# A change to a kernel

A Trainium2 kernel in raw Bass. Each change is traced through the code before it is run; then its result is given, and at the end why.

## The inputs

From the reference program:

~~~python
kernel_name = 'mk_prb_d2_jaxref_r8_5c1fb0'
~~~

The reference program's inputs, by name, type and shape:

~~~text
L0_attn_x: float32 [16, 256, 128]
L0_attn_q_w: float32 [128, 128]
L0_attn_q_b: float32 [128]
L0_attn_k_w: float32 [128, 128]
L0_attn_k_b: float32 [128]
L0_attn_v_w: float32 [128, 128]
L0_attn_v_b: float32 [128]
L0_attn_out_w: float32 [128, 128]
L0_attn_out_b: float32 [128]
L0_attn_proj: float32 [32, 8]
L0_attn_gamma: float32 [128]
L0_attn_beta: float32 [128]
L0_ffn_wqkv: float32 [2, 128, 1536]
L0_ffn_q_scale: float32 [2, 64]
L0_ffn_k_scale: float32 [2, 64]
L0_ffn_wo: float32 [2, 512, 128]
L0_ffn_ln_g: float32 [2, 128]
L0_ffn_ln_b: float32 [2, 128]
L0_ffn_w1: float32 [2, 128, 682]
L0_ffn_b1: float32 [2, 682]
L0_ffn_w2: float32 [2, 341, 128]
L0_ffn_b2: float32 [2, 128]
L1_attn_Wk: float32 [128, 128]
L1_attn_bk: float32 [128]
L1_attn_Wq: float32 [128, 128]
L1_attn_bq: float32 [128]
L1_attn_Wv: float32 [128, 128]
L1_attn_bv: float32 [128]
L1_attn_Wo: float32 [128, 128]
L1_attn_bo: float32 [128]
L1_ffn_Wr: float32 [128, 8]
L1_ffn_rb: float32 [8]
L1_ffn_W1: float32 [8, 128, 256]
L1_ffn_W2: float32 [8, 256, 128]
L1_ffn_W3: float32 [8, 128, 256]
L1_ffn_Ws1: float32 [128, 256]
L1_ffn_Ws2: float32 [256, 128]
L1_ffn_Ws3: float32 [128, 256]
~~~

## The kernel

This version passes the check below. Parts that the changes do not touch are left out, as marked.

~~~python
from contextlib import ExitStack
import numpy as np
import concourse.bass as bass
from concourse import mybir
ALU = mybir.AluOpType
ACT = mybir.ActivationFunctionType
AX = mybir.AxisListType
F32 = mybir.dt.float32
BF16 = mybir.dt.bfloat16
I32 = mybir.dt.int32
P = 128
BATCHES, SEQ, D = 16, 256, 128
G = 2
T = G * SEQ
TT = T // P
TURNS = BATCHES // G
FH, FD, FM = 16, 8, 32
LH, LD, WIN, DEPTH = 8, 64, 64, 2
INNER = LH * LD
# ... lines 20 to 22 left out
EX, EH = 8, 256
# ... lines 24 to 27 left out
COUNTS = {
    "xnT_ps": 1, "favor_qk_ps": 2, "favor_map_ps": 8, "favor_v_ps": 1, "favor_score_ps": 32,
    "favor_pv": 8, "favor_den": 2, "favor_out_ps": 1,
    "loc_raw_ps": 16, "loc_ss_ps": 4, "loc_sum_ps": 2, "loc_rT_ps": 2, "loc_rb_ps": 8, "loc_v_ps": 8,
# ... lines 32 to 38 stand in the diff
    "loc_sq": 16, "loc_ss": 2, "loc_rT": 2, "loc_v": 8, "loc_nmT": 4, "loc_p": 32,
    "glu_h": 4, "glu_sq": 2, "glu_gain": 1, "glu_gate": 6,
# ... lines 41 to 44 left out
    "loc_rec": 8, "loc_o": 8, "loc_x": 4, "loc_lo": 4, "glu_lo": 1,
    "glu_cen": 1, "glu_var": 2, "glu_rs": 2, "glu_hn": 1, "glu_gs": 3, "glu_as": 3, "glu_hid": 6, "glu_x": 1,
    "x1": 1, "xn2": 1, "att_v": 1, "att_rec": 2, "att_mx": 32, "att_nm": 1, "att_o": 2, "route_l": 1, "route_w": 1,
# ... lines 48 to 52 left out
LOADS = {
    "first": ("ident", "cols"),
    "gated": ("w1", "b1", "center"),
    "favor": ("fw", "aw", "block8", "projT"),
    "local": ("rotary", "wqkv0", "rows"),
    "tables": ("sumrow", "causal", "sumcol", "ident4", "headrow", "winmask", "nmrow", "bandmask", "den", "mean"),
    "rest": ("wo", "w2", "wqkv1", "wr", "rb", "pick", "rank", "mw3", "mw1", "mw2"),
}
def consts():
    f, b = np.float32, mybir.dt.np(BF16)
    p = np.arange(P)
    c = {}
    c["ident"] = np.eye(P, dtype=f)
    c["ident4"] = np.tile(np.eye(P), (1, 4)).astype(b)
    c["block8"] = ((p[:, None] % 32) // FD == p[None, :] // FM).astype(f)
    tri = (p[:, None] <= p[None, :]).astype(f)
    c["causal"] = np.concatenate([tri, np.ones((P, P), f), tri], 1)
# ... lines 70 to 73 left out
    c["winmask"] = np.concatenate([np.where(o, 0, NEG) for o in (ok0, ok1)] * G, 1).astype(b)
    kk, qq = p[:, None], np.arange(192)[None, :]
    band = np.where((qq >= kk) & (qq <= kk + WIN), 0, NEG)
    c["bandmask"] = np.concatenate([band, band[:, :P]], 1).astype(b)
    nr = np.zeros((P, 2, P))
    for g in range(2):
        nr[p % 32 // 2 == g, g] = 1
    c["nmrow"] = nr.astype(b)
    ss = np.zeros((P, 2, 32))
    for g in range(2):
        ss[p, g, 4 * g + p // 32] = 1
    c["sumrow"] = ss.astype(f)
    sc = np.zeros((P, 16))
# ... lines 87 to 89 left out
    c["sumcol"] = sc.astype(f)
    hs = np.zeros((16, 4, P))
# ... lines 92 to 94 left out
    c["headrow"] = np.tile(hs, (3, 1, 1)).astype(b)
    c["ones2"] = np.ones((2, AH * T // 2), b)
# ... lines 97 to 102 stand in the diff
    c["rank"] = np.tile(EX - np.arange(EX, dtype=f), (P, 1))
    half = np.arange(0, LD, 2, dtype=f)
    inv = (f(1) / f(10000.0) ** (half / f(LD))).astype(f)
    t = np.arange(SEQ, dtype=f)
    fr = (t[:, None] * inv[None]).astype(f)
    base = (half + f(0.4 * LD)) / f(1.4 * LD)
    sc = (base[None] ** ((t - SEQ // 2) / f(WIN // 2))[:, None]).astype(f)
    tabs = [np.cos(fr) * sc * f(8), np.sin(fr) * sc * f(8), np.cos(fr) / sc, np.sin(fr) / sc]
    c["rotary"] = np.stack([np.tile(x.T, (4, 1)) for x in tabs], 1).astype(f)
    return c
def build(nc, w, x, out):
    with ExitStack() as ctx:
        def sb(name, shape, dt=F32):
            return ctx.enter_context(nc.sbuf_tensor(name, shape, dt))
        bank = [ctx.enter_context(nc.psum_tensor(f"bank{i}", [P, 512], F32)) for i in range(8)]
        sem = {n: ctx.enter_context(nc.semaphore(n)) for n in COUNTS}
# ... lines 119 to 125 left out
        W = {}
# ... lines 127 to 138 left out
        w1s = W["w1"]
        b1s = sb("b1s", [P, DEPTH * 6])
# ... lines 141 to 146 stand in the diff
        mv = sb("mv", [P, TT, 2])
        st_in = sb("st_in", [P, TT, 6])
# ... lines 149 to 152 left out
        hT = sb("hT", [P, G, SEQ + 1])
# ... lines 154 to 160 left out
        ftm = sb("ftm", [P, TT, D])
        heads = sb("heads", [P, G, 2 * SEQ])
# ... lines 163 to 168 left out
        lv = sb("lv", [P, TT, INNER])
# ... lines 170 to 174 left out
        cen = sb("cen", [P, T])
        csq = lsq[:, 0, :]
# ... lines 177 to 196 left out
        xw = [cen[:], xB[:]]
# ... lines 198 to 203 left out
        rsm = sb("rsm", [P, 8, TT])
        silu = sb("silu", [P, 2, T])
# ... lines 206 to 219 stand in the diff
                   "loc_sT": "quad", "loc_wo": "quad", "loc_den": "norm", "final": "acc",
                   "route_T": "seven", "moe_g": "seven", "moe_w": "seven", "moe_u": "seven", "att_max": "seven",
                   "att_nmT": "seven", "favor_qk": "seven", "favor_v": "spare", "att_v": "acc", "att_sT": "five", "loc_pv": "norm", "loc_nmT": "rows", "favor_out": "norm"}
        turns_of = {n: 0 for n in RINGS}
# ... lines 224 to 230 stand in the diff
            last_in[i] = (freed_by, count, ahead, last_in[i] if i in last_in else None)
        def favor_jobs(*slot):
            if slot in FAVOR_AT:
                quad = FAVOR_AT[slot]
                if quad % 4 == 0:
                    job("favor_pv", quad // 4, "favor_att", quad // 4 + 1)
                for n in range(4 * quad, 4 * quad + 4):
# ... lines 238 to 243 left out
                job("moe_u", n, "moe_h", n + 1)
        for l in range(DEPTH):
# ... lines 246 to 256 stand in the diff
            favor_jobs(l, "sums")
            job("loc_rT", l, "loc_rT", l + 1)
# ... lines 259 to 262 left out
            for g in range(2):
                for i in range(4):
                    job("loc_max", 8 * l + 4 * g + i, "loc_mx", 8 * l + 4 * g + (i if g == 0 else (i + 1) % 4) + 1)
# ... lines 266 to 280 left out
            if l == 0:
                favor_jobs(l, "mean")
                job("glu_mean", l, "glu_cen", l + 1)
                job("glu_var", l, "glu_var", l + 1)
                favor_jobs(l, "var")
                job("glu_rb", l, "glu_hn", l + 1)
                favor_jobs(l, "gain")
# ... lines 288 to 290 left out
            else:
                job("glu_cen", 0, "glu_sq", 2)
                for c in range(3):
# ... lines 294 to 296 left out
                        job("glu_var", 1, "glu_var", 2)
                    if c == 1:
# ... lines 299 to 311 stand in the diff
            for pair in MAX_AT[q][part] if q in MAX_AT else ():
                for i in (2 * pair, 2 * pair + 1):
# ... lines 314 to 341 left out
        def bank_of(name, k=0):
            return bank[AT[name, k][0]]
        def counters(eng, it):
            def now(name, count):
                return COUNTS[name] * (it + 1) + count
            def prior(name, count=None):
                return COUNTS[name] * it + (COUNTS[name] if count is None else count)
            def freed(name, k=0):
                i, before, ahead = AT[name, k]
                by, count, turn, held = before if before else last_in[i]
                if turn and before and it + 1 == TURNS and not ahead:
                    by, count, turn, held = held
                turn += it - ahead - (0 if before else 1)
                return sem[by], max(COUNTS[by] * (turn + 1) + count, 1)
# ... lines 356 to 359 left out
        def _(sp):
            sp.dma_start(x_in[:], x[0]).then_inc(x_in_sem, 16)
            for group, names in LOADS.items():
                for n in names:
                    if n in ("wqkv0", "wqkv1"):
                        l = ("wqkv0", "wqkv1").index(n)
                        sp.dma_start(W["wqkv"][:, l, :], w["wqkv"][:, l, :]).then_inc(loaded[group], 16)
# ... lines 367 to 398 left out
            sp.wait_ge(stored, 16 * (TURNS + 1))
        @block.gpsimd
        def _(pool):
            nc.gpsimd.memset(hT[:], 0.0).then_inc(started, 1)
# ... lines 403 to 411 left out
            for it in range(TURNS):
                now, prior, freed = counters(pool, it)
                def rotate(l):
                    for p, (qk, g) in enumerate(PAIRS):
                        m, c = 4 * l + p, 4 * qk + 2 * g
                        pool.wait_ge(sem["loc_c"], now("loc_c", 2 * m + 2))
                        nc.gpsimd.tensor_tensor(lc[:, c, :], lc[:, c, :], lsb[2 * (m % 2)],
                                                ALU.subtract).then_inc(sem["loc_rot"], 1)
# ... lines 420 to 428 left out
                for q in range(1, EX + 1):
                    pool.wait_ge(sem["moe_w"], now("moe_w", q))
                    if q >= 3:
                        pool.wait_ge(sem["moe_u_ps"], now("moe_u_ps", 2 * q - 2))
                    nc.gpsimd.tensor_tensor(xw[q % 2], xn2T[:], wide_w[q % 2], ALU.mult).then_inc(sem["moe_xw"], 1)
                    if q == 1:
                        pool.wait_ge(sem["att_part2"], now("att_part2", 1))
                        nc.gpsimd.tensor_tensor(parts[:, :, 2, :], arest, parts[:, :, 1, :],
                                                ALU.subtract).then_inc(sem["att_part3"], 1)
        @block.tensor
        def _(pe):
            mm = nc.tensor.matmul
            I = W["ident"]
# ... lines 442 to 477 left out
            def early_value(it, j):
                now, prior, freed = counters(pe, it)
                pe.wait_ge(sem["hT"], now("hT", 2))
                pe.wait_ge(*freed("loc_v", j))
                b, t = divmod(j, 2)
                mm(bank_of("loc_v", j)[:], hT[:, b, t * P:(t + 1) * P],
                   W["wqkv"][:, 0, 2 * INNER:3 * INNER], start=True, stop=True).then_inc(sem["loc_v_ps"], 1)
# ... lines 485 to 492 left out
            def att_project(it, b):
                now, prior, freed = counters(pe, it)
                pe.wait_ge(sem["att_o"], now("att_o", b + 1))
# ... lines 496 to 510 left out
            pe.wait_ge(sem["loc_v"], COUNTS["loc_v"] + EARLY)
# ... lines 512 to 517 left out
            pe.wait_ge(*arrived("tables"))
            for it in range(TURNS):
# ... lines 520 to 531 left out
                def favor_score(quad):
# ... lines 533 to 536 left out
                    for k in range(4):
                        pe.wait_ge(*freed("favor_score", 4 * quad + k))
# ... lines 539 to 546 left out
                def favor_pv(quad):
# ... lines 548 to 552 left out
                    pe.wait_ge(sem["favor_p"], now("favor_p", 4 * quad + 4))
# ... lines 554 to 560 left out
                def favor_den(b):
                    pe.wait_ge(sem["favor_sums"], now("favor_sums", b + 1))
                    mm(bank_of("favor_pv", b)[:], W["den"][:], heads[:, b, :], start=True, stop=True).then_inc(
# ... lines 564 to 580 left out
                for l in range(DEPTH):
                    h = hT[:, :, 0:SEQ]
                    pe.wait_ge(sem["hT"], now("hT", 2 + l))
                    if l:
                        pe.wait_ge(sem["glu_lo"], now("glu_lo", 1))
                    if it == 0 and l == 0:
                        pe.wait_ge(sem["xnT"], now("xnT", 1))
                        pe.wait_ge(sem["favor_qk"], now("favor_qk", 2))
                        pe.wait_ge(sem["loc_v"], now("loc_v", EARLY))
                    def sums(g):
# ... lines 591 to 593 left out
                        for qk in range(2):
                            for ab in range(2):
                                r0 = 64 * qk + 32 * ab
# ... lines 597 to 602 stand in the diff
                            pe.wait_ge(*freed("loc_raw", n))
                            mm(bank_of("loc_raw", n)[:], W["wqkv"][:, l, c * P:(c + 1) * P], h,
                               start=True, stop=True).then_inc(sem["loc_raw_ps"], 1)
                        if l == 0 and p % 2 == 0:
                            favor_map(p // 2)
# ... lines 608 to 625 stand in the diff
                        last = mm(bank_of("loc_sum", l)[:, j * 16:j * 16 + 16], lsq[:, 0, j * P:(j + 1) * P],
                                  W["sumcol"][:], start=True, stop=True)
                    last.then_inc(sem["loc_sum_ps"], 1)
                    values(3)
                    favor_heads(l, "sums")
# ... lines 631 to 633 left out
                    for j in range(TT):
                        last = nc.tensor.transpose(o[:, j * P:(j + 1) * P],
                                                   lr3[:, j, :, :].rearrange("p a h -> p (a h)"),
                                                   W["ident4"][:, 0:P])
# ... lines 638 to 640 left out
                    for p in range(4):
                        pe.wait_ge(*freed("loc_rb", 4 * l + p))
                        o = bank_of("loc_rb", 4 * l + p)
                        mm(o[:], W["headrow"][:, p, :], lrT[:], start=True, stop=True).then_inc(sem["loc_rb_ps"], 1)
                        favor_heads(l, "rb", p)
                    for g in range(2):
                        k = 8 * l + 4 * g
                        for i in range(4):
                            pe.wait_ge(*freed("loc_max", k + i))
# ... lines 650 to 703 left out
                    def loc_pv(k):
# ... lines 705 to 714 left out
                        pe.wait_ge(*freed("loc_pv", k))
                        pe.wait_ge(sem["loc_v"], now("loc_v", TT * (l + 1)))
# ... lines 717 to 723 left out
                        last.then_inc(sem["loc_pv"], 1)
                    for n in range(5):
# ... lines 726 to 734 left out
                        if n >= 1:
                            loc_pv(k - 1)
                    if it == 0 and l == 0:
                        pe.wait_ge(*arrived("rest"))
                    for b in range(G):
# ... lines 740 to 746 left out
                    if l == 0:
                        favor_heads(l, "mean")
                        pe.wait_ge(*freed("glu_mean", l))
# ... lines 750 to 756 stand in the diff
                        for j in range(TT):
                            last = mm(o[:, j:j + 1], csq[:, j * P:(j + 1) * P], W["mean"][:, 0:1], start=True, stop=True)
                        last.then_inc(sem["glu_var_ps"], 1)
                        favor_heads(l, "var")
# ... lines 761 to 763 left out
                        for j in range(TT):
                            last = mm(o[:, j * P:(j + 1) * P], rs[:, j:j + 1].broadcast_to([P, P]), I[:],
                                      start=True, stop=True)
                        last.then_inc(sem["glu_rb_ps"], 1)
                        favor_heads(l, "gain")
                        pe.wait_ge(sem["glu_hn"], now("glu_hn", l + 1))
                        for c, (r0, m) in enumerate(HC):
                            pe.wait_ge(*freed("glu_g", 3 * l + c))
                            o = bank_of("glu_g", 3 * l + c)
                            mm(o[0:m, :], w1s[:, l, HID + r0:HID + r0 + m], cen[:], start=True, stop=True).then_inc(sem["glu_g_ps"], 1)
                            pe.wait_ge(*freed("glu_a", 3 * l + c))
                            o = bank_of("glu_a", 3 * l + c)
                            mm(o[0:m, :], w1s[:, l, r0:r0 + m], cen[:], start=True, stop=True).then_inc(sem["glu_a_ps"], 1)
                    else:
                        pe.wait_ge(*freed("glu_cen"))
                        for b in range(G):
                            pe.wait_ge(sem["glu_h"], now("glu_h", 3 + b))
                            pe.wait_ge(sem["loc_lo"], now("loc_lo", 3 + b))
# ... lines 782 to 784 left out
                        for c, (r0, m) in enumerate(HC):
# ... lines 786 to 791 left out
                            if c == 0:
                                pe.wait_ge(*freed("glu_var", 1))
                                o = bank_of("glu_var", 1)
                                pe.wait_ge(sem["glu_sq"], now("glu_sq", 2))
# ... lines 796 to 813 left out
                    else:
                        for j in range(TT):
                            mm(o[:, j * P:(j + 1) * P], xB[:, j * P:(j + 1) * P], I[:], start=(j == 0), stop=False,
                               skip_group_check=True)
                        pe.wait_ge(sem["favor_done"], now("favor_done", 1))
                        for j in range(TT):
                            mm(o[:, j * P:(j + 1) * P], I[:], x1[:, j, :], start=False, stop=False, skip_group_check=True)
# ... lines 821 to 825 left out
                    last.then_inc(sem["glu_out_ps"], 1)
                    if l == 0:
# ... lines 828 to 834 stand in the diff
                transpose4(o, ftm, "xn2T_ps")
                pe.wait_ge(sem["xn2T"], now("xn2T", 1))
# ... lines 837 to 841 left out
                last.then_inc(sem["route_ps"], 1)
# ... lines 843 to 848 left out
                for j in range(TT):
                    last = mm(o[:, j * P:(j + 1) * P], xn2T[:, j * P:(j + 1) * P], W["aw"][:, 2, :],
# ... lines 851 to 857 stand in the diff
                        pe.wait_ge(*freed("moe_g", n))
                        mm(bank_of("moe_g", n)[:], W["mw3"][:, ORDER[q], i * P:(i + 1) * P], xn2T[:],
                           start=True, stop=True).then_inc(sem["moe_g_ps"], 1)
                def expert_weight(q):
                    pe.wait_ge(*freed("moe_w", q))
                    pe.wait_ge(sem["route_T"], now("route_T", 1))
                    mm(bank_of("moe_w", q)[:], W["pick"][:, ORDER[q]:ORDER[q] + 1].broadcast_to([3 * EX, P]), wT,
                       start=True, stop=True).then_inc(sem["moe_w_ps"], 1)
                def expert_unit(q):
                    if q:
                        pe.wait_ge(sem["moe_xw"], now("moe_xw", q))
                    for i in range(2):
                        n = 2 * q + i
                        pe.wait_ge(*freed("moe_u", n))
                        mm(bank_of("moe_u", n)[:], W["mw1"][:, ORDER[q], i * P:(i + 1) * P], xw[q % 2] if q else xn2T[:],
                           start=True, stop=True).then_inc(sem["moe_u_ps"], 1)
                def expert_out(q):
# ... lines 875 to 882 left out
                    last.then_inc(sem["moe_out_ps"], 1)
# ... lines 884 to 954 left out
                def att_pv(quad):
                    b, i = divmod(quad, 4)
                    if i == 0:
                        pe.wait_ge(*freed("att_pv", b))
                        pe.wait_ge(sem["att_v"], now("att_v", 1))
                    o = bank_of("att_pv", b)
                    pe.wait_ge(sem["att_p"], now("att_p", 4 * quad + 4))
                    side = i // 2 * SEQ
                    for kt in range(2):
                        for j in range(4):
                            last = mm(o[32 * j:32 * j + 32, side:side + SEQ], avz[:, 2 * b + kt, 4 * i + j, :],
                                      apr[(4 * quad + j) % 8][:, kt * SEQ:(kt + 1) * SEQ],
                                      start=(i == 0 and kt == 0), stop=(i == 3 and kt == 1), skip_group_check=True)
# ... lines 968 to 975 stand in the diff
                    if pair >= 2 and pair % 2 == 1:
                        att_pv((pair - 3) // 2)
                    if pair == 12:
                        att_den(0)
                att_project(it, 0)
# ... lines 981 to 987 stand in the diff
            A = nc.scalar.activation
            for n in reversed(COUNTS):
# ... lines 990 to 992 left out
            def shifted(src, name, k):
                A(hT[0:64, :, 0:SEQ], src[0:64, :].rearrange("p (b t) -> p b t", b=G), ACT.Copy).then_inc(sem[name], 1)
                A(hT[64:P, :, 1:SEQ + 1], src[64:P, :].rearrange("p (b t) -> p b t", b=G), ACT.Copy).then_inc(sem[name], 1)
            def turn_input(it):
                now, prior, freed = counters(act, it)
                act.wait_ge(sem["xnT_ps"], now("xnT_ps", 1))
                shifted(bank_of("xnT"), "hT", 0)
                A(xnT[:], bank_of("xnT")[:], ACT.Copy).then_inc(sem["xnT"], 1)
            def early_value(it, j):
                now, prior, freed = counters(act, it)
                act.wait_ge(sem["loc_v_ps"], now("loc_v_ps", j + 1))
                A(lv[:, j, :], bank_of("loc_v", j)[:], ACT.Copy).then_inc(sem["loc_v"], 1)
# ... lines 1005 to 1010 left out
            def queries(it):
# ... lines 1012 to 1017 left out
                for i in range(2):
                    act.wait_ge(sem["favor_qk"], now("favor_qk", i + 1))
                    A(fsq[:, i, :], fqk[:, i, :], ACT.Square).then_inc(sem["favor_sq"], 1)
            turn_input(0)
            for j in range(EARLY):
                early_value(0, j)
            act.wait_ge(prep, 1)
            queries(0)
            act.wait_ge(prep, 13)
# ... lines 1027 to 1038 stand in the diff
                            for i in range(c - 1, c + 3):
                                act.wait_ge(sem["favor_map_ps"], now("favor_map_ps", i + 1))
                                A(phi[:, i, :], bank_of("favor_map", i)[:], ACT.Exp, bias=phibias[:, 0:1]).then_inc(
# ... lines 1042 to 1053 stand in the diff
                        spread_values("favor_v")
                    act.wait_ge(sem["loc_rT_ps"], now("loc_rT_ps", l + 1))
                    A(lrT[:], bank_of("loc_rT", l)[0:48, 0:256].bitcast(BF16), ACT.Copy).then_inc(sem["loc_rT"], 1)
# ... lines 1057 to 1059 left out
                    A(heads[:, l, :], bank_of("favor_pv", l)[:], ACT.Copy).then_inc(sem["favor_sums"], 1)
                    for k in range(16 * l, 16 * l + 16):
                        if k % 8 == 0:
                            g = k // 8 % 2
                            act.wait_ge(sem["loc_nmT_ps"], now("loc_nmT_ps", 2 * l + g + 1))
                            A(lnmT[:, g, :], bank_of("loc_nmT", 2 * l + g)[:, 0:256].bitcast(BF16), ACT.Copy).then_inc(
                                sem["loc_nmT"], 1)
                        act.wait_ge(sem["loc_sT_ps"], now("loc_sT_ps", k + 1))
                        if k >= 8:
                            act.wait_ge(sem["loc_pv"], now("loc_pv", k // 4 - 1))
                        A(lp[k % 8], bank_of("loc_sT", k)[:, 0:LSPAN], ACT.Exp).then_inc(sem["loc_p"], 1)
                    A(warm[:], W["ident"][:, 0:1], ACT.Gelu)
                    for b in range(G):
                        t = slice(b * SEQ, (b + 1) * SEQ)
# ... lines 1074 to 1081 stand in the diff
                            if n >= 2:
                                act.wait_ge(sem["glu_hid"], now("glu_hid", n - 1))
                            A(gate[0:m, n % 2, :], bank_of("glu_g", n)[0:m, :], ACT.Gelu,
                                    bias=b1s[0:m, 6 * l + 2 * c + 1:6 * l + 2 * c + 2]).then_inc(sem["glu_gate"], 1)
                    else:
                        act.wait_ge(sem["glu_cen_ps"], now("glu_cen_ps", 1))
                        A(csq, bank_of("glu_cen")[:], ACT.Square).then_inc(sem["glu_sq"], 1)
                        act.wait_ge(sem["glu_rb_ps"], now("glu_rb_ps", 2))
                        A(cen[:], bank_of("glu_rb", 1)[:], ACT.Copy).then_inc(sem["glu_gain"], 1)
# ... lines 1091 to 1095 left out
                    if l == 0:
                        act.wait_ge(sem["glu_x"], now("glu_x", 1))
                        A(hT[64:P, :, 1:SEQ + 1], xB[64:P, :].rearrange("p (b t) -> p b t", b=G), ACT.Copy).then_inc(
                            sem["hT"], 1)
                if it + 1 < TURNS:
                    turn_input(it + 1)
                if it + 1 < TURNS:
# ... lines 1103 to 1108 stand in the diff
                    act.wait_ge(sem["att_qk_ps"], now("att_qk_ps", i + 1))
                    A(aqk[:, i, :], bank_of("att_qk", i)[:], ACT.Identity, bias=apb[:, i:i + 1],
# ... lines 1111 to 1115 left out
                A(parts[:, :, 0, :], aqk, ACT.Copy).then_inc(sem["att_part1"], 1)
                A(warm[:], W["ident"][:, 0:1], ACT.Silu)
                def gates(q):
                    for n in (2 * q, 2 * q + 1):
                        act.wait_ge(sem["moe_g_ps"], now("moe_g_ps", n + 1))
# ... lines 1121 to 1123 left out
                def widen(q):
                    act.wait_ge(sem["moe_w_ps"], now("moe_w_ps", q))
                    if q >= 3:
                        act.wait_ge(sem["moe_xw"], now("moe_xw", q - 2))
# ... lines 1128 to 1134 stand in the diff
                act.wait_ge(sem["favor_pv"], now("favor_pv", 8))
                spread_values("att_v")
                widen(1)
                act.wait_ge(sem["att_rest"], now("att_rest", 1))
                A(parts[:, :, 1, :], arest, ACT.Copy).then_inc(sem["att_part2"], 1)
                gates(1)
                for q in range(2, EX + 1):
                    widen(q)
                    gates(q)
                    if q == EX:
                        act.wait_ge(sem["att_nmT_ps"], now("att_nmT_ps", 1))
                        act.wait_ge(sem["nm_out"], prior("nm_out"))
                        A(anmT[:], bank_of("att_nmT")[0:2 * AH, 0:256].bitcast(BF16), ACT.Copy).then_inc(sem["att_nmT"], 1)
                A(warm[:], W["ident"][:, 0:1], ACT.Exp)
                if it + 1 < TURNS:
                    queries(it + 1)
                for k in range(G * AH):
                    act.wait_ge(sem["att_sT_ps"], now("att_sT_ps", k + 1))
                    if k >= 8:
                        act.wait_ge(sem["att_pv"], now("att_pv", k // 4 - 1))
                    A(apr[k % 8], bank_of("att_sT", k)[:], ACT.Exp).then_inc(sem["att_p"], 1)
                    if k == 21:
                        act.wait_ge(sem["att_pv"], now("att_pv", 4))
                        act.wait_ge(sem["favor_out_ps"], now("favor_out_ps", 1))
                        A(heads[:, 0, :], bank_of("att_pv", 0)[:], ACT.Copy).then_inc(sem["att_sums"], 1)
                act.wait_ge(sem["att_pv"], now("att_pv", 8))
                A(heads[:, 1, :], bank_of("att_pv", 1)[:], ACT.Copy).then_inc(sem["att_sums"], 1)
        @block.vector
        def _(dve):
# ... lines 1164 to 1167 left out
            def link(ins):
                step[0] += 1
                ins.then_inc(sem["vec_step"], 1)
                dve.wait_ge(sem["vec_step"], COUNTS["vec_step"] + step[0])
# ... lines 1172 to 1235 left out
            def tables(l):
# ... lines 1237 to 1267 left out
            dve.wait_ge(*arrived("tables"))
            for it in range(TURNS):
# ... lines 1270 to 1272 left out
                def favor_out(b):
                    share = ftm[:].rearrange("p t d -> p (t d)")
                    dve.wait_ge(sem["favor_den"], now("favor_den", b + 1))
                    link(V.reciprocal(share, bank_of("favor_pv", b)[:]))
                    V.tensor_tensor(heads[:, b, :], heads[:, b, :], share, ALU.mult).then_inc(sem["favor_att"], 1)
                def favor_heads(*slot):
                    if slot in FAVOR_AT:
                        quad = FAVOR_AT[slot]
                        if quad >= 2:
                            dve.wait_ge(sem["favor_pv"], now("favor_pv", quad - 1))
# ... lines 1283 to 1286 left out
                for l in range(DEPTH):
                    if it == 0 and l == 1:
                        dve.wait_ge(*arrived("rest"))
                    for p, (qk, g) in enumerate(PAIRS):
# ... lines 1291 to 1296 left out
                        if p == 0:
                            if l:
                                dve.wait_ge(sem["loc_sT_ps"], now("loc_sT_ps", 16))
                            else:
                                dve.wait_ge(sem["att_pv"], prior("att_pv"))
# ... lines 1302 to 1321 left out
                    V.tensor_tensor(lr3[:, :, 2, :], rest, lr3[:, :, 1, :], ALU.subtract).then_inc(sem["loc_rs"], 1)
# ... lines 1323 to 1331 left out
                    for g in range(2):
# ... lines 1333 to 1335 left out
                            V.tensor_reduce(lmx[:, :, i, g], bank_of("loc_max", 8 * l + h)[:].rearrange("p (j k) -> p j k", j=TT),
                                            AX.X, ALU.max).then_inc(sem["loc_mx"], 1)
# ... lines 1338 to 1341 left out
                        V.scalar_tensor_tensor(lo, mx, -1.0, hi, ALU.mult, ALU.subtract).then_inc(sem["loc_nm"], 1)
                    favor_out(l)
                    for n in range(4):
# ... lines 1345 to 1347 left out
                        V.reciprocal(lrec[:, k % 2, :], bank_of("loc_den", k)[:, 0:SEQ]).then_inc(sem["loc_rec"], 1)
                        dve.wait_ge(sem["loc_rec"], now("loc_rec", k + 1))
                        dve.wait_ge(sem["loc_pv"], now("loc_pv", k + 1))
# ... lines 1351 to 1354 left out
                        if k == 5:
# ... lines 1356 to 1361 left out
                            if it + 1 < TURNS:
                                input_scale(it + 1)
                    for b in range(G):
# ... lines 1365 to 1368 left out
                        dve.wait_ge(sem["loc_x"], now("loc_x", n + 1))
                        V.tensor_copy(hT[0:64, b, 0:SEQ], xB[0:64, t]).then_inc(sem["loc_lo"], 1)
# ... lines 1371 to 1382 stand in the diff
                        link(V.tensor_scalar(ra[:, TT:2 * TT], mv[:, :, 1], 1e-6, None, ALU.add))
                        for j in range(TT):
                            ins = V.scalar_tensor_tensor(res[:, j, :], res[:, j, :], mv[:, j, 0:1], W["rows"][:, 2, :],
                                                         ALU.subtract, ALU.mult)
# ... lines 1387 to 1390 left out
                    rsqrt(2 * TT if l or it + 1 < TURNS else TT).then_inc(sem["glu_rs"], 1)
                    if l == 0 and it + 1 < TURNS:
                        dve.wait_ge(sem["glu_rs"], now("glu_rs", 1))
                        input_root()
                    favor_heads(l, "var")
# ... lines 1396 to 1402 left out
                    if l == 0:
                        dve.wait_ge(sem["glu_rb_ps"], now("glu_rb_ps", l + 1))
                        V.tensor_tensor(cen[:], cen[:], bank_of("glu_rb", l)[:], ALU.mult).then_inc(sem["glu_hn"], 1)
# ... lines 1406 to 1441 left out
                    if l == 0:
# ... lines 1443 to 1445 left out
                        V.tensor_copy(hT[0:64, :, 0:SEQ], xB[0:64, :].rearrange("p (b t) -> p b t", b=G)).then_inc(
                            sem["glu_lo"], 1)
                norm(bank_of("glu_out", 1)[:].rearrange("p (t d) -> p t d", t=TT), ftm, 1e-5).then_inc(sem["xn2"], 1)
                dve.wait_ge(sem["route_ps"], now("route_ps", 1))
                R = [route[:, i, :].rearrange("p (t e) -> p t e", t=TT) for i in range(10)]
                wide = lambda a: a.unsqueeze(2).broadcast_to([P, TT, EX])
# ... lines 1452 to 1470 left out
                V.tensor_tensor(rsm[:, 3, :], rsm[:, 7, :], rsm[:, 0, :], ALU.subtract).then_inc(sem["route_d"], 1)
# ... lines 1472 to 1484 left out
                V.tensor_tensor(wf3[:, :, 2, :], rest, wf3[:, :, 1, :], ALU.subtract).then_inc(sem["route_w"], 1)
                dve.wait_ge(sem["att_part1"], now("att_part1", 1))
                V.tensor_tensor(arest, aqk, parts[:, :, 0, :], ALU.subtract).then_inc(sem["att_rest"], 1)
                def expert_hidden(q):
                    for n in (2 * q, 2 * q + 1):
                        dve.wait_ge(sem["moe_u_ps"], now("moe_u_ps", n + 1))
                        dve.wait_ge(sem["moe_silu"], now("moe_silu", n + 1))
                        if q >= 2:
                            dve.wait_ge(sem["moe_out_ps"], now("moe_out_ps", q - 1))
# ... lines 1494 to 1513 left out
                V.scalar_tensor_tensor(anm[:, :, 1, :], amx[:], -1.0, anm[:, :, 0, :], ALU.mult,
                                       ALU.subtract).then_inc(sem["att_nm"], 1)
                expert_hidden(EX)
                for b in range(G):
                    share = ftm[:].rearrange("p t d -> p (t d)")
# ... lines 1519 to 1527 stand in the diff
def kernel(**inputs):
# ... lines 1529 to 1533 left out
    def spread(v):
        return np.broadcast_to(v, (P,) + v.shape)
# ... lines 1536 to 1540 left out
    def sides(m):
        n = m.shape[1]
        o = np.zeros((2, 4, 2, 16, n), np.float32)
# ... lines 1544 to 1562 left out
    wqkv = g("L0_ffn_wqkv").transpose(1, 0, 2)
# ... lines 1564 to 1599 left out
~~~

## The check

Each version is built for the chip and then run in the instruction-level simulator with its race detector on. The run must end, and the outputs must be finite and agree with the reference within bounds. A version can fail by a data race, a semaphore race, a deadlock, NaN or inf, wrong values, a read of memory that it has not written, or a refusal by the build. The simulator fills memory that was never written with NaN and refuses most reads of bytes that still belong to an earlier tile.

## Change 1, to the kernel above

~~~diff
--- before.py
+++ after.py
@@ -32,7 +32,7 @@
     "loc_max_ps": 16, "loc_nmT_ps": 4, "loc_sT_ps": 32, "loc_den": 8, "loc_pv": 8, "loc_wo_ps": 4,
     "glu_mean_ps": 1, "glu_cen_ps": 1, "glu_var_ps": 2, "glu_rb_ps": 2, "glu_a_ps": 6, "glu_g_ps": 6, "glu_out_ps": 2,
     "xn2T_ps": 1, "att_qk_ps": 2, "att_v_ps": 1, "att_max_ps": 32, "att_nmT_ps": 1, "att_sT_ps": 32,
-    "att_pv": 8, "att_den": 2, "route_ps": 1, "moe_g_ps": 18, "moe_u_ps": 18, "moe_out_ps": 9,
+    "att_pv": 8, "att_den": 2, "att_rows_ps": 1, "route_ps": 1, "moe_g_ps": 18, "moe_u_ps": 18, "moe_out_ps": 9,
     "route_T_ps": 1, "moe_w_ps": 8,
     "final_ps": 1,
     "x_kept": 1, "xnT": 1, "hT": 3, "favor_qk": 2, "favor_sq": 2, "favor_phi": 8, "favor_sums": 2, "att_sums": 2,
@@ -97,6 +97,9 @@
     den = np.zeros((P, P))
     den[p // 16 * 16 + 8, p] = 1
     c["den"] = den.astype(f)
+    den8 = np.zeros((P, 8))
+    den8[np.arange(8) * 16 + 8, np.arange(8)] = 1
+    c["den8"] = den8.astype(f)
     c["mean"] = np.full((P, P), 1.0 / D, f)
     c["center"] = (np.eye(P) - 1.0 / D).astype(f)
     c["pick"] = (np.arange(3 * EX)[:, None] % EX == np.arange(EX)[None, :]).astype(b)
@@ -141,6 +144,7 @@
         apb = sb("apb", [P, 2])
         phibias = sb("phibias", [P, 1])
         warm = sb("warm", [P, 1])
+        quot = sb("quot", [P, 32])
         x_in = sb("x_in", [P, TT, D])
         x1 = sb("x1", [P, TT, D])
         st = sb("st", [P, TT, 6])
@@ -206,14 +210,14 @@
         sq4 = [lsq[:, 0, :], lsq[:, 1, :], silu[:, 0, :], silu[:, 1, :]]
         dnm = nc.dram_tensor("dnm", [2, AH, T], BF16, kind="Internal").ap()
         block = ctx.enter_context(nc.Block())
-        EARLY = 2
+        EARLY = 3
         FAVOR_AT = {(0, "raws"): 0, (0, "sums"): 1, (0, "rb", 0): 2, (0, "rb", 2): 3,
-                    (0, "mean"): 4, (0, "var"): 5, (0, "gain"): 6, (1, "raws"): 7}
+                    (0, "mean"): 4, (0, "var"): 5, (0, "gain"): 6, (1, "sums"): 7}
         FAVOR_PV = {(0, "sums"): 0, (0, "rb", 0): 1, (0, "rb", 2): 2, (0, "nmT"): 3,
-                    (0, "var"): 4, (0, "gain"): 5, (0, "out"): 6, (1, "sums"): 7}
+                    (0, "var"): 4, (0, "gain"): 5, (0, "out"): 6, (1, "nmT"): 7}
         ORDER = [EX] + list(range(EX))
-        MAX_AT = {3: ((), (0,), (1, 2)), 4: ((3,), (4,), (5,)), 5: ((6,), (7,), (8,)),
-                  6: ((9,), (10,), (11,)), 7: ((12,), (13,), (14, 15))}
+        MAX_AT = {3: ((), (), (0, 1)), 4: ((2,), (3,), (4, 5)), 5: ((6,), (7,), (8,)),
+                  6: ((9,), (10,), (11, 12)), 7: ((13,), (14,), (15,))}
         RINGS = {"short": range(0, 6), "long": range(6, 8), "quad": range(0, 4), "norm": range(4, 8), "rows": [3, 7, 3, 6], "wide": [4, 5, 6, 0], "wide1": [4, 5, 7, 0],
                  "five": range(0, 5), "seven": [0, 1, 2, 3, 4, 7, 5], "acc": [6], "tail": [7, 5], "spare": [7], "late": [5]}
         RING_OF = {"favor_pv": "long", "att_pv": "tail", "loc_ss": "long",
@@ -224,7 +228,7 @@
         LONG = [("glu_var", 1), ("glu_rb", 1)]
         last_in, first_in, AT = {}, {}, {}
         def job(name, k, freed_by, count, ahead=0):
-            ring = "late" if (name, k, ahead) == ("loc_v", 1, 1) else ("quad", "wide", "quad", "wide1")[k // 4] if name == "loc_max" else "long" if (name, k) in LONG else RING_OF[name] if name in RING_OF else "short"
+            ring = "late" if (name, k, ahead) == ("loc_v", 2, 1) else ("quad", "wide", "quad", "wide1")[k // 4] if name == "loc_max" else "long" if (name, k) in LONG else RING_OF[name] if name in RING_OF else "short"
             i = RINGS[ring][turns_of[ring] % len(RINGS[ring])]
             turns_of[ring] += 1
             AT[name, k] = (i, last_in[i] if i in last_in else None, ahead)
@@ -246,11 +250,13 @@
             job("loc_ss", l, "loc_ss", l + 1)
             for c in range(8):
                 job("loc_raw", 8 * l + c, "loc_sq", 8 * l + c + 1)
+                if l == 1 and c == 5:
+                    job("loc_v", TT, "loc_v", TT + 1)
                 if l == 0 and c % 4 == 1:
                     for i in range(c - 1, c + 3):
                         job("favor_map", i, "favor_phi", i + 1)
             favor_jobs(l, "raws")
-            for j in range(0 if l else EARLY, TT - 1):
+            for j in range(1 if l else EARLY, TT - 1):
                 job("loc_v", TT * l + j, "loc_v", TT * l + j + 1)
             job("loc_sum", l, "loc_sum", l + 1)
             job("loc_v", TT * l + TT - 1, "loc_v", TT * l + TT)
@@ -299,13 +305,14 @@
                         job("glu_rb", 1, "glu_gain", 1)
             job("glu_out", l, "x1" if l else "glu_x", 1)
         job("xnT", 0, "xnT", 1, ahead=1)
-        job("loc_v", 0, "loc_v", 1, ahead=1)
+        for j in range(2):
+            job("loc_v", j, "loc_v", j + 1, ahead=1)
         job("xn2T", 0, "xn2T", 1)
         job("route", 0, "route_l", 1)
         for i in range(2):
             job("att_qk", i, "att_qk", i + 1)
         job("att_v", 0, "att_v", 1)
-        job("loc_v", 1, "loc_v", 2, ahead=1)
+        job("loc_v", 2, "loc_v", 3, ahead=1)
         def weight_job(q):
             job("moe_w", q, "moe_w", q)
         def max_jobs(q, part):
@@ -597,6 +604,11 @@
                                 last = mm(bank_of("loc_ss", l)[r0:r0 + 32, :], W["sumrow"][:, g, :], sq4[2 * qk + ab],
                                           start=(g == 0), stop=(g == 1), skip_group_check=True)
                         last.then_inc(sem["loc_ss_ps"], 1)
+                    def values(j):
+                        pe.wait_ge(*freed("loc_v", TT * l + j))
+                        b, t = divmod(j, 2)
+                        mm(bank_of("loc_v", TT * l + j)[:], hT[:, b, t * P:(t + 1) * P],
+                           W["wqkv"][:, l, 2 * INNER:3 * INNER], start=True, stop=True).then_inc(sem["loc_v_ps"], 1)
                     for p, (qk, g) in enumerate(PAIRS):
                         for ab in range(2):
                             n, c = 8 * l + 2 * p + ab, 4 * qk + 2 * g + ab
@@ -608,18 +620,15 @@
                         if it and l == 0 and p == 0:
                             att_project(it - 1, 1)
                         if p == 2:
+                            if l:
+                                values(0)
                             sums(0)
-                    def values(j):
-                        pe.wait_ge(*freed("loc_v", TT * l + j))
-                        b, t = divmod(j, 2)
-                        mm(bank_of("loc_v", TT * l + j)[:], hT[:, b, t * P:(t + 1) * P],
-                           W["wqkv"][:, l, 2 * INNER:3 * INNER], start=True, stop=True).then_inc(sem["loc_v_ps"], 1)
                     if l:
-                        values(0)
                         values(1)
                     favor_heads(l, "raws")
                     sums(1)
-                    values(2)
+                    if l:
+                        values(2)
                     pe.wait_ge(*freed("loc_sum", l))
                     pe.wait_ge(sem["loc_ss"], now("loc_ss", l + 1))
                     for j in range(TT):
@@ -750,7 +759,7 @@
                         o = bank_of("glu_mean", l)
                         pe.wait_ge(sem["glu_h"], now("glu_h", 2))
                         pe.wait_ge(sem["loc_lo"], now("loc_lo", 2))
-                        mm(o[:], W["mean"][:], h, start=True, stop=True).then_inc(sem["glu_mean_ps"], 1)
+                        mm(o[:], W["center"][:], h, start=True, stop=True).then_inc(sem["glu_mean_ps"], 1)
                         pe.wait_ge(*freed("glu_var", l))
                         o = bank_of("glu_var", l)
                         pe.wait_ge(sem["glu_sq"], now("glu_sq", l + 1))
@@ -828,7 +837,8 @@
                         favor_heads(l, "out")
                 if it + 1 < TURNS:
                     turn_input(it + 1)
-                    early_value(it + 1, 0)
+                    for j in range(2):
+                        early_value(it + 1, j)
                 pe.wait_ge(*freed("xn2T"))
                 o = bank_of("xn2T")
                 pe.wait_ge(sem["xn2"], now("xn2", 1))
@@ -851,7 +861,7 @@
                               start=True, stop=True)
                 last.then_inc(sem["att_v_ps"], 1)
                 if it + 1 < TURNS:
-                    early_value(it + 1, 1)
+                    early_value(it + 1, 2)
                 def expert_gate(q):
                     for i in range(2):
                         n = 2 * q + i
@@ -968,8 +978,19 @@
                     last.then_inc(sem["att_pv"], 1)
                 def att_den(b):
                     pe.wait_ge(sem["att_sums"], now("att_sums", b + 1))
-                    mm(bank_of("att_pv", b)[:], W["den"][:], heads[:, b, :], start=True, stop=True).then_inc(
-                        sem["att_den"], 1)
+                    if b == 0:
+                        mm(bank_of("att_pv", b)[:], W["den"][:], heads[:, b, :], start=True, stop=True).then_inc(
+                            sem["att_den"], 1)
+                    else:
+                        for i in range(4):
+                            last = mm(bank_of("att_pv", b)[:, 8 * i:8 * i + 8], heads[:, b, i * P:(i + 1) * P], W["den8"][:],
+                                      start=True, stop=True)
+                        last.then_inc(sem["att_den"], 1)
+                def att_rows():
+                    pe.wait_ge(sem["att_rec"], now("att_rec", 2))
+                    for i in range(4):
+                        last = mm(bank_of("att_pv", 1)[:, i * P:(i + 1) * P], ftm[:, i, :], I[:], start=True, stop=True)
+                    last.then_inc(sem["att_rows_ps"], 1)
                 for pair in range(G * AH // 2 + 2):
                     if pair < G * AH // 2:
                         att_sT(pair)
@@ -981,7 +1002,8 @@
                 att_den(1)
                 if it + 1 < TURNS:
                     favor_values(it + 1)
-                else:
+                att_rows()
+                if it + 1 == TURNS:
                     att_project(it, 1)
         @block.scalar
         def _(act):
@@ -1027,12 +1049,20 @@
             for it in range(TURNS):
                 now, prior, freed = counters(act, it)
                 for l in range(DEPTH):
+                    def local_value(j):
+                        n = TT * l + j
+                        act.wait_ge(sem["loc_v_ps"], now("loc_v_ps", n + 1))
+                        if l:
+                            act.wait_ge(sem["loc_pv"], now("loc_pv", 4))
+                        A(lv[:, j, :], bank_of("loc_v", n)[:], ACT.Copy).then_inc(sem["loc_v"], 1)
                     for c in range(8):
                         n = 8 * l + c
                         act.wait_ge(sem["loc_c"], now("loc_c", n + 1))
                         if c >= 4:
                             act.wait_ge(sem["loc_ss_ps"], now("loc_ss_ps", 2 * l + 1))
                         A(sq4[c % 4], bank_of("loc_raw", n)[:], ACT.Square).then_inc(sem["loc_sq"], 1)
+                        if l == 1 and c == 5:
+                            local_value(0)
                         if l == 0 and c % 4 == 1:
                             if c == 1:
                                 act.wait_ge(sem["att_pv"], prior("att_pv"))
@@ -1042,12 +1072,8 @@
                                     sem["favor_phi"], 1)
                     act.wait_ge(sem["loc_ss_ps"], now("loc_ss_ps", 2 * l + 2))
                     A(lsq[:, 0, :], bank_of("loc_ss", l)[:], ACT.Copy).then_inc(sem["loc_ss"], 1)
-                    for j in range(0 if l else EARLY, TT):
-                        n = TT * l + j
-                        act.wait_ge(sem["loc_v_ps"], now("loc_v_ps", n + 1))
-                        if l:
-                            act.wait_ge(sem["loc_pv"], now("loc_pv", 4))
-                        A(lv[:, j, :], bank_of("loc_v", n)[:], ACT.Copy).then_inc(sem["loc_v"], 1)
+                    for j in range(1 if l else EARLY, TT):
+                        local_value(j)
                     if l == 0:
                         act.wait_ge(sem["favor_v_ps"], now("favor_v_ps", 1))
                         act.wait_ge(sem["att_pv"], prior("att_pv"))
@@ -1074,8 +1100,8 @@
                         act.wait_ge(sem["loc_x"], now("loc_x", 2 * l + b + 1))
                         A(hT[64:P, b, 1:SEQ + 1], xB[64:P, t], ACT.Copy).then_inc(sem["glu_h"], 1)
                     if l == 0:
-                        act.wait_ge(sem["glu_cen"], now("glu_cen", l + 1))
-                        A(csq, cen[:], ACT.Square).then_inc(sem["glu_sq"], 1)
+                        act.wait_ge(sem["glu_mean_ps"], now("glu_mean_ps", 1))
+                        A(csq, bank_of("glu_mean", l)[:], ACT.Square).then_inc(sem["glu_sq"], 1)
                         for c, (r0, m) in enumerate(HC):
                             n = 3 * l + c
                             act.wait_ge(sem["glu_g_ps"], now("glu_g_ps", n + 1))
@@ -1103,6 +1129,8 @@
                     early_value(it + 1, 0)
                 act.wait_ge(sem["xn2"], now("xn2", 1))
                 A(x1[:].rearrange("p t d -> p (t d)"), bank_of("glu_out", 1)[:], ACT.Copy).then_inc(sem["x1"], 1)
+                if it + 1 < TURNS:
+                    early_value(it + 1, 1)
                 act.wait_ge(sem["xn2T_ps"], now("xn2T_ps", 1))
                 A(xn2T[:], bank_of("xn2T")[:], ACT.Copy).then_inc(sem["xn2T"], 1)
                 for i in range(2):
@@ -1128,7 +1156,7 @@
                     A(wide_w[q % 2], bank_of("moe_w", q)[:], ACT.Copy).then_inc(sem["moe_w"], 1)
                 gates(0)
                 if it + 1 < TURNS:
-                    early_value(it + 1, 1)
+                    early_value(it + 1, 2)
                 act.wait_ge(sem["route_T_ps"], now("route_T_ps", 1))
                 A(wT, bank_of("route_T")[0:3 * EX, 0:256].bitcast(BF16), ACT.Copy).then_inc(sem["route_T"], 1)
                 act.wait_ge(sem["att_v_ps"], now("att_v_ps", 1))
@@ -1371,12 +1399,8 @@
                     if l == 0 and it + 1 < TURNS:
                         input_moments(it + 1)
                     if l == 0:
-                        dve.wait_ge(sem["glu_mean_ps"], now("glu_mean_ps", l + 1))
-                        dve.wait_ge(sem["glu_h"], now("glu_h", 2))
-                        dve.wait_ge(sem["loc_lo"], now("loc_lo", 2))
-                        V.tensor_tensor(cen[:].rearrange("p (b t) -> p b t", b=G), hT[:, :, 0:SEQ],
-                                              bank_of("glu_mean", l)[:].rearrange("p (b t) -> p b t", b=G),
-                                              ALU.subtract).then_inc(sem["glu_cen"], 1)
+                        dve.wait_ge(sem["glu_sq"], now("glu_sq", 1))
+                        V.tensor_copy(cen[:], bank_of("glu_mean", l)[:]).then_inc(sem["glu_cen"], 1)
                     favor_heads(l, "mean")
                     if l:
                         moments(res)
@@ -1519,9 +1543,16 @@
                     dve.wait_ge(sem["att_den"], now("att_den", b + 1))
                     if b:
                         dve.wait_ge(sem["att_o"], now("att_o", 1))
-                    V.reciprocal(share, bank_of("att_pv", b)[:]).then_inc(sem["att_rec"], 1)
-                    dve.wait_ge(sem["att_rec"], now("att_rec", b + 1))
-                    V.tensor_tensor(heads[:, b, :], heads[:, b, :], share, ALU.mult).then_inc(sem["att_o"], 1)
+                    if b == 0:
+                        V.reciprocal(share, bank_of("att_pv", b)[:]).then_inc(sem["att_rec"], 1)
+                        dve.wait_ge(sem["att_rec"], now("att_rec", 1))
+                        V.tensor_tensor(heads[:, b, :], heads[:, b, :], share, ALU.mult).then_inc(sem["att_o"], 1)
+                    else:
+                        link(V.reciprocal(quot[:], bank_of("att_pv", b)[:, 0:32]))
+                        V.tensor_copy(share.rearrange("p (h r) -> p h r", r=16),
+                                      quot[:].unsqueeze(2).broadcast_to([P, 32, 16])).then_inc(sem["att_rec"], 1)
+                        dve.wait_ge(sem["att_rows_ps"], now("att_rows_ps", 1))
+                        V.tensor_tensor(heads[:, b, :], heads[:, b, :], bank_of("att_pv", b)[:], ALU.mult).then_inc(sem["att_o"], 1)
                 if it + 1 == TURNS:
                     turn_output(it)
 _WEIGHTS = None
~~~

### Trace

1. Hunks in order, by what they touch.
 - `COUNTS` gains `"att_rows_ps": 1`, a new semaphore.
 - `consts()` gains `den8`, [128, 8] fp32.
 - SBUF gains `quot` [P, 32], 128 bytes per partition.
 - `EARLY` goes from 2 to 3. Favor quad 7 moves to (1,"sums"), its pv to (1,"nmT"), and the `MAX_AT` pairs shift.
 - Bank jobs: `loc_v` 2 takes the late ring, `loc_v` 4 moves between `loc_raw` 13 and 14, and `loc_v` 0 and 1 follow `xnT`.
 - PE: `values` is defined earlier, and `values(0)` of layer 1 is issued at p == 2. `glu_mean` uses `W["center"]`. Three early values are issued. `att_den(1)` becomes four small products with `W["den8"]`, and `att_rows` is added.
 - ACT: `local_value` is added, and the square reads the `glu_mean` bank.
 - DVE: `cen` becomes a copy of that bank. For b == 1 the reciprocal goes through `quot` and `ftm`, then multiplies by PSUM.

2. Layer 1 values. PE order is `loc_raw` 8 to 13, then `values(0)` as `loc_v` 4, then `sums(0)`. ACT at c == 5 has squared `loc_raw` 13 and then waits for `loc_v_ps` at now(5). Could the two wait on each other? Squares for c >= 4 wait for `loc_ss_ps` at now(3), which `sums(0)` supplies. `values(0)` sits before `sums(0)` and needs only its bank. In the six-bank short ring the user six turns before `loc_v` 4 is `loc_raw` 8, freed by `loc_sq` 9. That square is c = 0 and needs no `loc_ss_ps`, so PE goes on. `loc_raw` 14 then needs `loc_sq` 10, which is c = 1. No cycle.

3. The value counts. In layer 1, PE issues values 0, 1, 2 and 3, and ACT takes 0 and then range(1, 4). In layer 0, PE has three early values and `values(3)`, and ACT takes range(3, 4). Each side makes 8 per turn, matching `"loc_v": 8`. `lv` in layer 1 is overwritten only after `loc_pv` reaches now(4), the end of layer 0's products. This closes.

4. Early values of the next turn. PE issues 0 and 1 after `turn_input` and 2 after `att_v`. ACT copies 0, then 1 after `x1`, then 2 after `gates(0)`. The order on each side is 0, 1, 2, and the thresholds j + 1 agree. `bank_of("loc_v", 2)` is bank 5 by the late ring. Whether `loc_v` 1 can also land in bank 5 during the prologue depends on the ring position, which comes from left-out jobs. That point stays undecided and carries no finding.

5. Centering. `center` = I - 1/D, so `W["center"]` against `h` gives h minus its mean over the 128 features, the value `cen` held before. The matrix is symmetric, so lhsT needs no transpose. `center` is in LOADS under "gated"; the early PE wait for that group is in left-out lines.
 ACT squares the bank after `glu_mean_ps`. DVE waits for `glu_sq` at now(1) and then copies the same bank. Does this create the ACT and VectorE bank collision that the Trainium skill's PSUM page warns of? The `glu_sq` wait keeps the two reads apart, and each instruction has only one PSUM tensor input. The DVE waits on `glu_h` and `loc_lo` go with the removed read of `hT`. PE still waits for both before reading it. This closes.

6. Favor moves. Quad 7 is scored at (1,"sums"), and its pv comes at (1,"nmT"). Layer 0 already places quad 3's pv at "nmT" ahead of the same ACT copy into `heads[:, l, :]`. The layer 1 calls at these hooks are partly in left-out lines. `MAX_AT` still lists pairs 0 to 15 once each: 0–1, 2–5, 6–8, 9–12, 13–15. No count changes.

7. The new denominator arithmetic. For i = 0..3, `heads[:, 1, i*P:(i+1)*P]` is a [128, 128] stationary operand and `den8` a [128, 8] moving one. Output columns 8i..8i+7 hold head h's sum from row 16h+8. The products use disjoint columns and none accumulates, so four `start=True` flags in one bank lose no data. The reciprocal over [:, 0:32] reads just those columns. The copy repeats each 16 times, giving 512 columns of `ftm`. `ftm[:, i, :]` against `I` transposes each block into bank columns i*128 onward, so row 16h + r holds head h's reciprocal per query. The last multiply has one SBUF input and one PSUM input, which is legal.

8. Ordering of that chain. `att_sums` 2 precedes `att_den`. `link` orders `quot` against its copy. `att_rec` 2 precedes `att_rows`, so the bank is not overwritten while it is being read. `att_rows_ps` precedes the final multiply and `att_o` 2. For b == 0, `att_rec` 1 still orders the reciprocal against its use. Between `att_den(1)` and `att_rows`, PE runs `favor_values(it + 1)`. `favor_v` is in bank 7, and `att_pv` 0 and 1 take the tail ring [7, 5], so 1 is in bank 5. Bank 7 needs only b == 0 work from DVE, so no cycle appears. `ftm` is rewritten only after the `att_o` step on DVE, which itself waits for PE's read.

9. The operand `W["den8"]`: who writes its SBUF bytes? `consts()` makes a host array only. SP loads through `for group, names in LOADS.items(): for n in names:`. The "tables" tuple is `("sumrow", "causal", "sumcol", "ident4", "headrow", "winmask", "nmrow", "bandmask", "den", "mean")`. "den" is there and "den8" is not. Groups first, gated, favor, local and rest do not name it either. The diff has no hunk on LOADS, none on the SP or GpSimd code, and no memset or copy into `W["den8"]`.

10. Can an existing general load cover it? `ones2` is also in `consts()` and outside LOADS, so a special load elsewhere is possible for it. Such an unchanged special line could not name the new `den8`. A catch-all over unlisted weights could, but lines 127–138 and 367–398 are left out and nothing printed shows one. The printed loader is driven by LOADS alone. Likewise `arrived("tables")` would not count the transfer.

11. Consequence. If `W` is built from the weight dictionary, `W["den8"]` is an SBUF tensor that nothing fills. In turn 0, after the second `att_sums`, `mm(..., heads[:, b, i * P:(i + 1) * P], W["den8"][:], ...)` reads it. Its contents are the simulator's NaN fill, and the reciprocal would carry that into half of the attention output. If `W` is instead built from LOADS names, the lookup itself fails at build time. The allocation lines are left out, so the first form is only the likelier one. No schedule avoids it, since no write exists at all.

12. Ranking. The unloaded `den8` is certain on the printed lines and is met at the first turn's `att_den(1)`. The prologue bank question of step 4 is only possible. The forecast is a read of never-written memory, with NaN or a build-time lookup error as the nearest alternatives.

Verdict before the run: it reads memory that it has not written, or goes out of bounds (chance of passing: 8 in 100).

### Result

The version read memory that it had not written, or went out of bounds.

~~~text
RuntimeError: Attempt to read data for sbuf tensor w_den8 (id: 17) accessed memory that's uninitialized
~~~

## Trying a fix

Steps 9 and 11 found this: `w_den8` in the message is `W["den8"]`, read by `att_den(1)`. It needs a DMA that PE has awaited; the "tables" group, already holding `den`, supplies both. The diff adds no other constant to `consts()`, so no second entry is missing.

~~~diff
--- before.py
+++ after.py
@@ -56,5 +56,5 @@
     "favor": ("fw", "aw", "block8", "projT"),
     "local": ("rotary", "wqkv0", "rows"),
-    "tables": ("sumrow", "causal", "sumcol", "ident4", "headrow", "winmask", "nmrow", "bandmask", "den", "mean"),
+    "tables": ("sumrow", "causal", "sumcol", "ident4", "headrow", "winmask", "nmrow", "bandmask", "den", "den8", "mean"),
     "rest": ("wo", "w2", "wqkv1", "wr", "rb", "pick", "rank", "mw3", "mw1", "mw2"),
 }
~~~

SP's loop over `LOADS` will now fill `den8`, and PE passes `arrived("tables")` before its first turn. The main new risk is the target of `arrived`, in left-out lines: it likely follows the tuple's length, but a fixed count would leave a wait short. A hidden second fault could be the release of `att_pv` 1, if its left-out job names `att_rec`, because DVE now reads that bank after it. A pass remains likelier. Chance of passing: 82 in 100.

The patched version passed the check.

The run confirms that `den8` now arrives before its read and that the target of `arrived("tables")` needed no other edit; what that target counts was a guess at left-out lines, as was the release of `att_pv` 1. The patch cures the fault and gives up no part of the change. The simulator reported no fault in the other hunks, but none was tested alone, and the patched version was not run on a chip.

## Why change 1 failed

The rule that decides the case is that a matmul's operand must be written before it is read; it comes from the check. Before the change `att_den` read `W["den"]` for both batches, and the "tables" tuple lists that name.

A chip would be harmed too (not run): by the code the product would use whatever bytes lay there, so the denominators of the second batch would be arbitrary.

The trace in hindsight. Step 9 decided it, from the printed tuples and the diff. Step 11 left open whether the tensor exists or the lookup fails while building; the run shows that it was allocated. Its other expectation, NaN carried into the output, did not come about in the simulator, which refused the read itself.

Step 4's doubt, whether `loc_v` 1 can share bank 5 in the prologue, hangs on left-out jobs; the patched version passes with those lines unchanged, so no fault showed in the simulator. Step 6 also rested partly on unseen layer 1 calls, and step 10 on unseen loader lines. Step 11's "no write exists at all" and step 12's "certain" were therefore too strong before the run, since step 10 had allowed for a catch-all load in the lines left out; the message settled that.

To carry over. When a change adds a constant table to a kernel whose loader walks a list of names, check that the new name stands in that list, or is written elsewhere, and that the write is awaited before the first read.
